# A change to a kernel

A Trainium2 kernel in raw Bass. Each change is traced through the code before it is run; then its result is given, and at the end why.

## The inputs

The reference program's inputs, by name, type and shape:

~~~text
x: float32 [2, 1024, 256]
cond_1024: float32 [2, 256]
L0_cond_weight: float32 [256, 256]
L0_ffn_W_in: float32 [256, 1024]
L0_ffn_b_in: float32 [1024]
L0_ffn_W_out: float32 [1024, 256]
L0_ffn_b_out: float32 [256]
L1_cond_W_f: float32 [256, 256]
L1_cond_b_f: float32 [256]
L1_cond_W_i: float32 [256, 256]
L1_cond_b_i: float32 [256]
L1_cond_W_h: float32 [256, 256]
L1_cond_b_h: float32 [256]
L1_ffn_gate_weight: float32 [8, 256]
L1_ffn_shared_gate_up: float32 [1876, 256]
L1_ffn_shared_down: float32 [256, 938]
L1_ffn_experts_gate_up: float32 [8, 1876, 256]
L1_ffn_experts_down: float32 [8, 256, 938]
~~~

## The kernel

This version passes the check below. Parts that the changes do not touch are left out, as marked.

~~~python
import concourse.bass as bass
from concourse import mybir
from contextlib import ExitStack
F32 = mybir.dt.float32
F16 = mybir.dt.float16
BF16 = mybir.dt.bfloat16
I32 = mybir.dt.int32
U32 = mybir.dt.uint32
ALU = mybir.AluOpType
ACT = mybir.ActivationFunctionType
AX = mybir.AxisListType
ABSMAX = bass.bass_isa.ReduceOp.absmax
P = 128
BATCH, SEQ, D = 2, 1024, 256
TOK = BATCH * SEQ
DC = D // P
FF = 1024
FC = FF // P
E = 8
TOPK = 2
I = 938
IC = -(-I // P)
HALF = I // 2
PAIRS = 2 * DC
DU = IC * D // PAIRS
PAIR = I + DU
SHIFT = PAIR
EW = PAIRS * PAIR
BANK = 512
BLK = 512
NB = TOK // BLK
PAIRS_H = NB * FC // 2
T = TOK // P
JT = TOPK * TOK // P + E
KT = T + JT
RING = 5
ROUTED = (T - 1) // RING
LAST = (KT - 1) // RING
assert 1 + ROUTED * RING == T and 1 + LAST * RING == KT
ROW = D + 4
INV, WGT, DST = D, D + 1, D + 2
SLOTS = (JT + 1) * P
OUTR = TOK + P
SHARED_SLOT = E - 1
ROUND = 1.5 * 2.0 ** 23
ROUND256 = ROUND * 256
EPS = 1e-8
TINY = 1e-30
TOP = 2.0 ** 14
TOP_SUM = 2.0 ** 15
UNITS = 2 * PAIRS
STEP_UNITS = {2: range(0, 3), 3: range(3, 6), 4: range(6, UNITS)}
BESIDE = {6: [(0, 0)], 7: [(0, 1)], 9: [(0, 2)], 10: [(0, 3)], 11: [(0, 4), (1, 0)], 12: [(1, 1)], 13: [(1, 2)],
          14: [(1, 3)], 15: [(1, 4)]}
FIRST_LATE = 2
SPLIT_TO = ROUTED + E - FIRST_LATE
SENDS = {9 + n: range(8 * n, 8 * n + 8) for n in range(4)}
TURN = (6, 7)
LOGITS, CHOOSE, PLACE = 6, 8, 9
LOGIT_BANKS = (2, 1)
def adaln_ffn_moe(nc, x_t, cond_t, cond_w, w_in_t, w_out, bias, rec_w, gate_w, experts, out):
    moved = nc.dram_tensor("moved_rows", (SLOTS, ROW), F32, kind="Internal").ap()
    ctx = ExitStack()
    with ctx:
        def sb(name, shape, dt=F32):
            return ctx.enter_context(nc.sbuf_tensor(name, shape, dt))
        def sem(name):
            return ctx.enter_context(nc.semaphore(name))
        W = sb("weight_slots", [P, SHIFT + E * EW])
        Wh = W[:].bitcast(F16)
        def chunks(ap, c):
            return ap.rearrange("p (c n) -> p c n", c=c)
        def raw(e):
            return e * EW + SHIFT
        NX = DC * TOK
# ... lines 76 to 83 left out
        wout = chunks(W[:, at:at + FC * D], FC)
# ... lines 85 to 92 left out
        def hid(b, f):
            g = raw(5) - FC * TOK + (b * FC + f) * BLK
            return W[:, g:g + BLK]
        def hid_pair(m):
            g = raw(5) - FC * TOK + 2 * m * BLK
            return W[:, g:g + 2 * BLK]
        def hid_halves(m):
            g = raw(5) - FC * TOK + 2 * (m - 2) * BLK
            return Wh[:, 2 * g:2 * g + 4 * BLK].rearrange("p (q h n) -> p q h n", q=2, h=2)
        assert raw(5) - FC * TOK - 4 * BLK >= raw(1) + 2 * FC * D
        def gsum(b, c):
            g = at + b * BLK // SEQ * (T // BATCH * ROW) + (b % (SEQ // BLK) * DC + c) * BLK
            return W[:, g:g + BLK]
# ... lines 106 to 109 left out
        rt = chunks(W[:, a5:a5 + 8 * P], 8)
        top = W[:, a5 + 8 * P:a5 + 9 * P].rearrange("p (t n) -> p t n", t=T)
# ... lines 112 to 129 left out
        before = sb("before", [P, P], BF16)
        ones = sb("ones", [P, P], BF16)
        notfirst = sb("notfirst", [P, E, T])
        wstat = sb("wstat", [P, 8, FC])
        amax = sb("amax", [P, 44])
        sc = sb("sc", [P, 8])
        wtop = sb("wtop", [P, 4])
# ... lines 137 to 155 left out
        wscale = sb("wscale", [P, 2])
# ... lines 157 to 173 left out
        ps = ctx.enter_context(nc.psum_tensor("ps", [P, 8 * BANK], F32))
        def bank(b, a=0, n=BANK):
            return ps[:, b * BANK + a:b * BANK + a + n]
        def unit_views(slot, n):
            a = slot * EW + (n // 2 * PAIR + n % 2 * I)
            w = (I, DU)[n % 2]
            return W[:, bass.ds(a + SHIFT, w)], Wh[:, bass.ds(a * 2, w)], Wh[:, bass.ds(a * 2 + w, w)]
        ld_cond = sem("ld_cond")
        ld_bias = sem("ld_bias")
        ld_small = sem("ld_small")
        ld_win = sem("ld_win")
        ld_wout = sem("ld_wout")
# ... lines 186 to 203 left out
        wstat_ready = sem("wstat_ready")
# ... lines 205 to 217 left out
        wtop_part = sem("wtop_part")
# ... lines 219 to 236 left out
        rows_ready = sem("rows_ready")
        logits_done = sem("logits_done")
        logits_kept = sem("logits_kept")
        shifted = sem("shifted")
        exp_done = sem("exp_done")
        chosen_ready = sem("chosen_ready")
        rank_done = sem("rank_done")
        ranks_kept = sem("ranks_kept")
        route_ready = sem("route_ready")
        weight_set = sem("weight_set")
        sent = sem("sent")
        owner_ready = sem("owner_ready")
        max_step = sem("max_step")
# ... lines 250 to 254 left out
        high_done = sem("high_done")
        low_done = sem("low_done")
        split_done = sem("split_done")
        xT_raw = sem("xT_raw")
        xT_ready = sem("xT_ready")
# ... lines 260 to 262 left out
        silu_ready = sem("silu_ready")
# ... lines 264 to 275 left out
        added = sem("added")
# ... lines 277 to 283 left out
        def _(sp):
# ... lines 285 to 289 left out
            sp.dma_start(win_raw, w_in_t).then_inc(ld_win, 16)
            sp.dma_start(bia[:], bias).then_inc(ld_bias, 16)
            sp.dma_start(wout, w_out).then_inc(ld_wout, 16)
            sp.dma_start(W[:, raw(SHARED_SLOT):raw(SHARED_SLOT) + EW], experts[E]).then_inc(ld_shared, 16)
            sp.dma_start(recw, rec_w).then_inc(ld_small, 16)
# ... lines 295 to 298 left out
            def load_expert(e):
                sp.dma_start(W[:, raw(e):raw(e) + EW], experts[e]).then_inc(ld_exp[e], 16)
# ... lines 301 to 308 left out
            def load_x(j, u):
                sp.dma_start(xin[:, u, :], moved[bass.ds(j * P, P), :]).then_inc(xin_ready[u], 16)
            def load_late(e):
                if e > FIRST_LATE:
                    sp.wait_ge(ld_late, 16 * (e - FIRST_LATE))
                sp.dma_start(W[:, raw(e):raw(e) + EW], experts[e]).then_inc(ld_late, 16)
            sp.wait_ge(hid_ready, BATCH * DC)
# ... lines 316 to 319 left out
            for j in range(RING):
                load_x(j, j)
            sp.wait_ge(xT_ready, T)
            sp.wait_ge(meta_ready, T)
            load_late(4)
            sp.wait_ge(owner_ready, 1)
            for j in range(RING, 3 * RING):
                sp.wait_ge(xT_ready, T + j - RING + 1)
                sp.wait_ge(meta_ready, T + j - RING + 1)
                load_x(j, j % RING)
# ... lines 330 to 347 left out
        def _(pool):
            G = nc.gpsimd
# ... lines 350 to 392 left out
            pool.wait_ge(wtop_part, 1)
            G.partition_all_reduce(wtop[:, 1:2], wtop[:, 0:1], P, ABSMAX).then_inc(wtop_all, 1)
            def full_max(v):
                pool.wait_ge(wmax_part, v + 1)
                pool.sem_inc(max_turn, 1)
                G.partition_all_reduce(all_max[:], own_max[:], P, ABSMAX).then_inc(wmax_all, 1)
# ... lines 399 to 405 left out
            full_max(0)
            def shared_high(units):
                pool.wait_ge(wscale_ready, 1)
                for n in units:
                    src, hi, _ = unit_views(SHARED_SLOT, n)
                    pool.wait_ge(low_done, n + 1)
                    G.tensor_scalar(hi, src, wscale[:, n % 2:n % 2 + 1], 0.0, ALU.mult, ALU.add).then_inc(high_done, 1)
            for n in range(1, NB * DC + 1):
                b, c = divmod(n - 1, DC)
# ... lines 415 to 424 left out
            def add(i, u):
                G.tensor_copy(idx[:, u:u + 1].bitcast(I32), dst[:, bass.ds(i, 1)]).then_inc(idx_ready, 1)
                pool.wait_ge(y_ready, i + 1)
                pool.wait_ge(added, (i + 2) * 16)
                pool.wait_ge(idx_ready, i + 1)
                pool.sem_inc(add_turn, 1)
                G.indirect_dma_start(out, bass.IndirectOffsetOnAxis(ap=idx[:, u:u + 1], axis=0), yb[:, u, :],
                                     None, compute_op=ALU.add).then_inc(added, 16)
            for k in range(T):
                if k == 2:
# ... lines 435 to 445 left out
                for n in SENDS.get(k, ()):
# ... lines 447 to 451 left out
                    G.indirect_dma_start(moved, bass.IndirectOffsetOnAxis(ap=slot_of[:, choice, t:t + 1], axis=0),
                                         rows[:, t, :], None).then_inc(sent, 16)
            for steps, splits in (((ROUTED, SPLIT_TO), True), ((SPLIT_TO, LAST), False)):
                with pool.Fori(*steps) as q:
# ... lines 456 to 462 left out
        def _(act):
            A = nc.scalar.activation
# ... lines 465 to 479 left out
                    act.wait_ge(wint_done, 2 * c + half + 1)
                    A(win_q[:, c, half * BANK:(half + 1) * BANK], bank(2 * c + half), ACT.Copy).then_inc(win_ready, 1)
            act.wait_ge(gsc_ready, 1)
            for b in range(NB):
                t = slice(b * BLK, (b + 1) * BLK)
                A(x0[:, :, t], x0[:, :, t], ACT.Identity, bias=big[:, 0:1], scale=sc[:, 2:3]).then_inc(xround, 1)
            for g in range(NB * FC):
                b, f = divmod(g, FC)
                act.wait_ge(mm1_done, g + 1)
                A(hid(b, f), bank((g + 4) % 8), ACT.Gelu, bias=b_in[:, f:f + 1],
                  scale=gsc[:, f:f + 1]).then_inc(gelu_done, 1)
            act.wait_ge(hsc_ready, 1)
            for m in range(PAIRS_H + 2):
# ... lines 493 to 500 left out
            def gates(n):
                b, c = divmod(n, DC)
                t = slice(b * BLK, (b + 1) * BLK)
                act.wait_ge(rec_done, n + 1)
                a = 3 * (n % 2)
                A(fgate[:, c, t], bank(a), ACT.Sigmoid, bias=b_rec[:, 0, c:c + 1])
                A(igate[:, c, t], bank(a + 1), ACT.Sigmoid, bias=b_rec[:, 1, c:c + 1])
                A(cand[:, c, t], bank(a + 2), ACT.Identity, bias=b_rec[:, 2, c:c + 1]).then_inc(gates_done, 1)
# ... lines 509 to 515 left out
            def drain_rows(t0):
                for t in range(t0, t0 + 4):
                    act.wait_ge(rowt_done, t0 + 4)
                    if t >= 4:
                        act.wait_ge(rows_ready, t - 3)
                    A(hrow[:, t % 4, :], bank(t // 2 % 2, t % 2 * D, D), ACT.Copy).then_inc(rows_raw, 1)
            drain_rows(0)
            drain_rows(4)
            gate_ps = ps[:, 0:2 * BANK].rearrange("p (b n) -> p b n", b=2)[:, :, 0:HALF]
            def silu_of(k, first=False):
                act.wait_ge(g_done, k + 1)
                act.wait_ge(meta_ready, k + 1)
                if not first:
                    act.wait_ge(h_ready, k)
                A(silu, gate_ps, ACT.Silu, scale=gup_inv[:, bass.ds(k, 1)]).then_inc(silu_ready, 1)
            def sum_h(k):
                act.wait_ge(h_ready, k + 1)
                A(work[:, 0:I], h, ACT.Abs, accum_out=h_inv[:, 0:1]).then_inc(h_summed, 1)
            def drain_y(i, u):
                act.wait_ge(d_done, i + 1)
                act.wait_ge(yscale_ready, i + 1)
                A(yb[:, u, :], bank(6, 0, D), ACT.Copy, scale=y_scale[:, bass.ds(i, 1)]).then_inc(y_ready, 1)
            def drain_x(k):
                act.wait_ge(xT_raw, k + 1)
                A(xT[:].rearrange("p s c t -> p (s c t)"), bank(7, 0, D).bitcast(F16), ACT.Copy).then_inc(xT_ready, 1)
            def high_h(k):
                act.wait_ge(t_done, k + 1)
                A(h_T[:, 0].rearrange("p c t -> p (c t)"), ps[:, 4 * BANK:6 * BANK], ACT.Copy).then_inc(hT_high, 1)
            def norm_h(k):
                act.wait_ge(h_step, k * 2 + 2)
                A(hn[:, 0:I], h, ACT.Copy, scale=h_inv[:, 2:3]).then_inc(hn_ready, 1)
            def high_halves(e, units):
                v = e + 1
                act.wait_ge(wscale_ready, v + 1)
                for n in units:
                    src, hi, _ = unit_views(e, n)
                    act.wait_ge(low_done, v * UNITS + (n + 1))
                    A(hi, src, ACT.Copy, scale=wscale[:, n % 2:n % 2 + 1]).then_inc(high_done, 1)
            drain_x(0)
            for u in range(4):
                act.wait_ge(stored[u], 16 * T // 4)
            for k in range(T):
                silu_of(k, k == 0)
                if k in TURN:
                    drain_rows(T // 2 + 4 * TURN.index(k))
                drain_x(k + 1)
                sum_h(k)
                if k == CHOOSE:
                    act.wait_ge(shifted, 1)
                    A(rt[:, 1, :], rt[:, 0, :], ACT.Exp).then_inc(exp_done, 1)
                if k >= 2:
                    if k >= 2 + RING:
                        act.wait_ge(added, (k + 1 - RING) * 16 + 16)
                    drain_y(k - 2, (k - 2) % RING)
                if k >= 1:
                    high_h(k - 1)
                if k == 0:
                    act.wait_ge(consts, 11)
                norm_h(k)
                for e, step in BESIDE.get(k, ()):
                    if step >= 2:
                        high_halves(e, STEP_UNITS[step])
            for steps, splits in (((ROUTED, SPLIT_TO), True), ((SPLIT_TO, LAST), False)):
                with act.Fori(*steps) as q:
                    for u in range(RING):
                        k = q * RING + (u + 1)
                        silu_of(k)
                        drain_x(q * RING + (u + 2))
                        sum_h(k)
                        act.wait_ge(added, (q * RING + (u + 3 - RING)) * 16)
                        drain_y(q * RING + (u - 1), (u - 1) % RING)
                        high_h(q * RING + u)
                        norm_h(k)
                        if splits and u >= 2:
                            high_halves(q - (ROUTED - FIRST_LATE), STEP_UNITS[u])
            act.wait_ge(added, 16 * (KT - RING + 1))
            drain_y(KT - 2, (KT - 2) % RING)
            high_h(KT - 1)
            act.wait_ge(added, 16 * (KT - RING + 2))
            drain_y(KT - 1, (KT - 1) % RING)
        @block.vector
        def _(dve):
            steps = [0]
            def then(ins):
                steps[0] += 1
                ins.then_inc(dve_step, 1)
                dve.wait_ge(dve_step, steps[0])
            V = nc.vector
            dve.wait_ge(ld_cond, 32)
# ... lines 605 to 612 left out
            V.reciprocal(dinv[:], dinv[:]).then_inc(dinv_ready, 1)
            def weight_scale(w, a):
                then(V.tensor_reduce(wstat[:, a, :], w, AX.X, ALU.max, apply_absolute_value=True))
                then(V.tensor_scalar(wstat[:, a, :], wstat[:, a, :], EPS, None, ALU.max))
                then(V.reciprocal(wstat[:, a + 1, :], wstat[:, a, :]))
                V.tensor_scalar(wstat[:, a + 2, :], wstat[:, a + 1, :], 127.0, None, ALU.mult)
                return V.tensor_scalar(wstat[:, a + 3, :], wstat[:, a, :], 1.0 / 127.0, None, ALU.mult)
# ... lines 620 to 625 left out
            then(V.tensor_scalar(win_raw, win_raw, ROUND + 127.0, ROUND - 128.0, ALU.min, ALU.max))
            V.tensor_scalar(win_raw, win_raw, ROUND, None, ALU.subtract).then_inc(winq_ready, 1)
            n = 0
            for b in range(NB):
                for c in range(DC):
                    n += 1
                    dve.wait_ge(x0_ready, n)
                    ins = V.tensor_reduce(amax[:, n - 1:n], x0[:, c, b * BLK:(b + 1) * BLK], AX.X, ALU.max,
                                          apply_absolute_value=True)
                    if n == 2:
                        dve.wait_ge(ld_wout, 16)
                        weight_scale(wout, 4).then_inc(wstat_ready, 1)
                        dve.wait_ge(wstat_ready, 1)
                        V.tensor_reduce(wtop[:, 0:1], wstat[:, 7, :], AX.X, ALU.max).then_inc(wtop_part, 1)
            then(ins)
            V.tensor_reduce(amax[:, 8:9], amax[:, 0:8], AX.X, ALU.max).then_inc(xmax_part, 1)
            dve.wait_ge(xmax_all, 1)
            then(V.tensor_scalar(sc[:, 0:1], amax[:, 9:10], EPS, None, ALU.max))
            then(V.reciprocal(sc[:, 1:2], sc[:, 0:1]))
            V.tensor_scalar(sc[:, 2:3], sc[:, 1:2], 32767.0, None, ALU.mult)
            then(V.tensor_scalar(sc[:, 3:4], sc[:, 0:1], 1.0 / 32767.0, None, ALU.mult))
            V.tensor_scalar(gsc[:], wstat[:, 3, :], sc[:, 3:4], None, ALU.mult).then_inc(gsc_ready, 1)
            for b in range(NB):
                t = slice(b * BLK, (b + 1) * BLK)
# ... lines 650 to 653 left out
                V.scalar_tensor_tensor(xq[:, 1, :, t], x0[:, :, t], ROUND, xq[:, 0, :, t], ALU.subtract,
                                       ALU.subtract).then_inc(xq_ready, 1)
            def maxima(slot, half):
                pairs = W[:, bass.ds(raw(slot) + half * 2 * PAIR, 2 * PAIR)].rearrange("p (q n) -> p q n", q=2)
                V.tensor_reduce(part_max[:, 0, half:half + 1], pairs[:, :, 0:I], AX.XY, ALU.max,
                                apply_absolute_value=True)
                V.tensor_reduce(part_max[:, 1, half:half + 1], pairs[:, :, I:PAIR], AX.XY, ALU.max,
                                apply_absolute_value=True).then_inc(max_step, 1)
            def own_maximum(v):
                dve.wait_ge(max_step, v * 2 + 2)
                V.tensor_reduce(own_max[:], part_max[:], AX.X, ALU.max).then_inc(wmax_part, 1)
            def weight_scales(v):
                dve.wait_ge(wmax_all, v + 1)
                col = bass.ds(v, 1)
                V.tensor_scalar(winv[:, :, col], all_max[:].unsqueeze(2), TINY, 1.0 / TOP, ALU.max, ALU.mult)
                V.tensor_scalar(winv_now[:], all_max[:], TINY, 1.0 / TOP, ALU.max, ALU.mult).then_inc(winv_ready, 1)
                dve.wait_ge(winv_ready, v + 1)
                V.reciprocal(wscale[:], winv_now[:]).then_inc(wscale_ready, 1)
                dve.wait_ge(wscale_ready, v + 1)
            for n in range(NB * FC):
                b, f = divmod(n, FC)
                dve.wait_ge(gelu_done, n + 1)
                ins = V.tensor_reduce(amax[:, 10 + n:11 + n], hid(b, f), AX.X, ALU.max,
                                      apply_absolute_value=True)
            then(ins)
            V.tensor_reduce(amax[:, 42:43], amax[:, 10:42], AX.X, ALU.max).then_inc(hmax_part, 1)
            dve.wait_ge(hmax_all, 1)
            then(V.tensor_scalar(sc[:, 5:6], amax[:, 43:44], EPS, None, ALU.max))
            then(V.reciprocal(sc[:, 6:7], sc[:, 5:6]))
            V.tensor_scalar(sc[:, 7:8], sc[:, 5:6], 1.0 / 32767.0, None, ALU.mult)
            V.tensor_scalar(sc[:, 4:5], sc[:, 6:7], 32767.0, None, ALU.mult).then_inc(hsc_ready, 1)
            dve.wait_ge(hsc_ready, 1)
            dve.wait_ge(wtop_all, 1)
            V.tensor_scalar(wtop[:, 3:4], wtop[:, 1:2], 2.0, sc[:, 7:8], ALU.mult, ALU.mult)
            then(V.reciprocal(wtop[:, 2:3], wtop[:, 1:2]))
            V.tensor_scalar(wsf[:], wstat[:, 7, :], wtop[:, 2:3], 0.5, ALU.mult, ALU.mult).then_inc(wsf_ready, 1)
            def split_hidden(m):
                if m < PAIRS_H:
                    dve.wait_ge(hround, m + 1)
                    V.tensor_scalar(hid_pair(m), hid_pair(m), ROUND + 32767.0, ROUND - 32768.0, ALU.min, ALU.max)\
                        .then_inc(hclamp, 1)
                if m >= 2:
                    dve.wait_ge(hhigh, m - 1)
                    halves = hid_halves(m - 2)
                    V.tensor_tensor(halves[:, :, 1, :], hid_pair(m - 2).rearrange("p (q n) -> p q n", q=2),
                                    halves[:, :, 0, :], ALU.subtract).then_inc(hq_ready, 1)
            def drain_x1(b):
                dve.wait_ge(xb_ready, DC)
                for c in range(DC):
                    g = DC * b + c
                    t = slice(b * BLK, (b + 1) * BLK)
                    dve.wait_ge(mm2_done, g + 1)
                    V.scalar_tensor_tensor(x1[:, c, t], bank(g), wtop[:, 3:4], x1[:, c, t], ALU.mult, ALU.add)\
                        .then_inc(x1_ready, 1)
            def low_halves(slot, v, units):
                for n in units:
                    src, hi, lo = unit_views(slot, n)
                    dve.wait_ge(high_done, v * UNITS + (n + 1))
                    V.scalar_tensor_tensor(lo, src, wscale[:, n % 2:n % 2 + 1], hi, ALU.mult, ALU.subtract)\
                        .then_inc(low_done, 1)
                if n == UNITS - 1:
                    dve.wait_ge(low_done, v * UNITS + (UNITS + 2))
                    dve.sem_inc(split_done, 1)
            def weight_step(e, step):
                if step < 2:
                    maxima(e, step)
                    if step == 1:
                        own_maximum(e + 1)
                else:
                    low_halves(e, e + 1, STEP_UNITS[step])
            dve.sem_inc(low_done, 2)
            for m in range(PAIRS_H + 2):
                split_hidden(m)
                if m >= FC and m % (FC // 2) == 2:
                    drain_x1(m // (FC // 2) - 2)
            drain_x1(NB - 2)
# ... lines 730 to 734 left out
            def gate_sum(b, c):
                t = slice(b * BLK, (b + 1) * BLK)
                n = DC * b + c + 1
                dve.wait_ge(gates_done, n)
                then(V.scalar_tensor_tensor(gsum(b, c), fgate[:, c, t], EPS, igate[:, c, t], ALU.add, ALU.add))
                V.reciprocal(gsum(b, c), gsum(b, c)).then_inc(inv_ready, 1)
            def recur(bb, c):
                t = slice(bb * SEQ, (bb + 1) * SEQ)
                dve.wait_ge(decay_ready, DC * (bb + 1) * (SEQ // BLK))
                f = fgate[:, c, t]
                V.tensor_tensor_scan(hT[:, c, t], f, f, cond[:, c, bb:bb + 1], ALU.mult, ALU.bypass)
                dve.wait_ge(info_ready, DC * (bb + 1) * (SEQ // BLK))
                suffix = cand[:, c, t]
                then(V.tensor_tensor_scan(suffix[:, ::-1], f[:, ::-1], f[:, ::-1], 1.0, ALU.mult, ALU.bypass))
                i = igate[:, c, t]
                then(V.tensor_tensor(i, i, suffix, ALU.mult))
                then(V.tensor_tensor_scan(suffix, i, i, 0.0, ALU.add, ALU.bypass))
                V.tensor_tensor(hT[:, c, t], hT[:, c, t], suffix, ALU.add).then_inc(hid_ready, 1)
            def make_rows(t0):
                dve.wait_ge(rows_raw, t0 + 4)
                then(V.tensor_reduce(rstat[:, 0, :], hrow, AX.X, ALU.max, apply_absolute_value=True))
                then(V.tensor_scalar(rstat[:, 1, :], rstat[:, 0, :], TINY, 1.0 / TOP, ALU.max, ALU.mult))
                then(V.reciprocal(rstat[:, 2, :], rstat[:, 1, :]))
                r = rows[:, t0:t0 + 4, :]
                V.tensor_copy(r[:, :, INV:INV + 1], rstat[:, 1, :].unsqueeze(2))
                V.memset(r[:, :, ROW - 1:ROW], 0.0)
                V.tensor_copy(r[:, :, DST:DST + 1].bitcast(I32), rowid[:, t0:t0 + 4].unsqueeze(2))
                for q in range(4):
                    halves = r[:, q, 0:D].bitcast(F16)
                    ins = V.tensor_scalar(halves[:, 0:D], hrow[:, q, :], rstat[:, 2, q:q + 1], None, ALU.mult)
                then(ins)
                for q in range(4):
                    halves = r[:, q, 0:D].bitcast(F16)
                    V.scalar_tensor_tensor(halves[:, D:2 * D], hrow[:, q, :], rstat[:, 2, q:q + 1], halves[:, 0:D],
                                           ALU.mult, ALU.subtract).then_inc(rows_ready, 1)
            def keep_logits(half):
                dve.wait_ge(logits_done, half + 1)
                V.tensor_copy(rt[:, 7, half * P // 2:(half + 1) * P // 2], bank(LOGIT_BANKS[half], 0, P // 2)).then_inc(logits_kept, 1)
                dve.wait_ge(logits_kept, half + 1)
            def take_shared_meta(k):
                dve.wait_ge(rows_ready, k + 1)
                V.tensor_tensor(gup_inv[:, k:k + 1], rows[:, k, INV:INV + 1], winv[:, 0, 0:1], ALU.mult)
                V.tensor_copy(out_wgt[:, k:k + 1], winv[:, 1, 0:1])
                V.tensor_copy(dst[:, k:k + 1], rowid[:, k:k + 1]).then_inc(meta_ready, 1)
# ... lines 779 to 793 left out
            make_rows(4)
            def te(i):
                return rt[:, i, :].rearrange("p (t e) -> p t e", e=E)
            def per_tile(i):
                return r1[:, i, :].unsqueeze(2).to_broadcast([P, T, E])
            def choose():
                logits = te(7)
                then(V.tensor_reduce(r1[:, 0, :], logits, AX.X, ALU.max))
                V.tensor_tensor(te(0), logits, per_tile(0), ALU.subtract).then_inc(shifted, 1)
                dve.wait_ge(exp_done, 1)
                then(V.tensor_reduce(r1[:, 1, :], te(1), AX.X, ALU.add))
                then(V.reciprocal(r1[:, 2, :], r1[:, 1, :]))
                then(V.tensor_tensor(te(2), te(1), per_tile(2), ALU.mult))
                for t in range(T):
                    ins = V.max(top[:, t, :], te(2)[:, t, :])
                then(ins)
                for t in range(T):
                    ins = V.max_index(topi[:, t, :], top[:, t, :], te(2)[:, t, :])
                then(ins)
                V.tensor_copy(topf[:], topi[:, :, 0:TOPK].rearrange("p t k -> p k t"))
                then(V.tensor_tensor(r1[:, 3, :], top[:, :, 0], top[:, :, 1], ALU.add))
                then(V.tensor_scalar(r1[:, 3, :], r1[:, 3, :], EPS, None, ALU.add))
                then(V.reciprocal(r1[:, 4, :], r1[:, 3, :]))
                V.tensor_tensor(r1[:, 5, :], top[:, :, 1], r1[:, 4, :], ALU.mult)
                V.tensor_tensor(r1[:, 6, :], top[:, :, 0], r1[:, 4, :], ALU.mult)
                experts_row = iota_f[:, 0:E].unsqueeze(1).to_broadcast([P, T, E])
                for k in range(TOPK):
                    ins = V.tensor_tensor(te(3 + k), experts_row, topf[:, k, :].unsqueeze(2).to_broadcast([P, T, E]),
                                          ALU.is_equal)
                then(ins)
                V.tensor_tensor(chosen[:], te(3), te(4), ALU.add).then_inc(chosen_ready, 1)
            def keep_ranks():
                dve.wait_ge(rank_done, 1)
                V.tensor_copy(te(7), bank(0, 0, P).rearrange("p (t e) -> p t e", e=E))
                V.tensor_copy(rt[:, 5, :].rearrange("p (e t) -> p e t", e=E),
                              bank(0, P, P).rearrange("p (t e) -> p e t", e=E)).then_inc(ranks_kept, 1)
                dve.wait_ge(ranks_kept, 1)
            def place():
                et = rt[:, 5, :].rearrange("p (e t) -> p e t", e=E)
                then(V.tensor_tensor_scan(rt[:, 6, :], notfirst.rearrange("p e t -> p (e t)"), rt[:, 5, :], 0.0,
                                          ALU.mult, ALU.add))
                count = rt[:, 6, :].rearrange("p (e t) -> p e t", e=E)
                then(V.tensor_scalar(r8[:, 0, :], count[:, :, T - 1], 1.0 / P, 0.5 - 0.5 / P, ALU.mult, ALU.add))
                then(V.tensor_scalar(r8[:, 1, :], r8[:, 0, :], ROUND, ROUND, ALU.add, ALU.subtract))
                then(V.tensor_scalar(r8[:, 2, :], r8[:, 1, :], 1.0, None, ALU.max))
                then(V.tensor_tensor_scan(r8[:, 3, :], r8[:, 2, :], r8[:, 2, :], 0.0, ALU.add, ALU.bypass))
                then(V.tensor_tensor(r8[:, 4, :], r8[:, 3, :], r8[:, 2, :], ALU.subtract))
                then(V.tensor_scalar(r8[:, 5, :], r8[:, 4, :], float(P), None, ALU.mult))
                then(V.tensor_tensor(rt[:, 5, :], rt[:, 6, :], rt[:, 5, :], ALU.subtract))
                then(V.tensor_tensor(te(7), te(7), et.rearrange("p e t -> p t e"), ALU.add))
                then(V.tensor_tensor(te(7), te(7), r8[:, 5, :].unsqueeze(1).to_broadcast([P, T, E]), ALU.add))
                for k in range(TOPK):
                    then(V.tensor_tensor(te(3 + k), te(3 + k), te(7), ALU.mult))
                    then(V.tensor_reduce(topf[:, k, :], te(3 + k), AX.X, ALU.add))
                V.tensor_copy(slot_of[:], topf[:])
                V.tensor_copy(rows[:, :, WGT:WGT + 1], r1[:, 6, :].unsqueeze(2)).then_inc(route_ready, 1)
                then(V.tensor_tensor(owner_f, r8[0:1, 3, :].unsqueeze(1).to_broadcast([1, JT + 1, E]),
                                     iota_f[0:1, :].unsqueeze(2).to_broadcast([1, JT + 1, E]), ALU.is_le))
                then(V.tensor_reduce(owner_r[:], owner_f, AX.X, ALU.add))
                then(V.tensor_scalar(owner_r[:], owner_r[:], E - 1.0, None, ALU.min))
                V.tensor_scalar(tile_v[0:1, T:KT + 1], owner_r[:], 1.0, None, ALU.add)
                V.tensor_scalar(tile_at[0:1, T:KT + 1], owner_r[:], 2.0 * EW, None, ALU.mult).then_inc(owner_ready, 1)
            up_ps = ps[:, 2 * BANK:4 * BANK].rearrange("p (b n) -> p b n", b=2)[:, :, 0:HALF]
            def times_up(k, first=False):
                dve.wait_ge(u_done, k + 1)
                dve.wait_ge(silu_ready, k + 1)
                if not first:
                    dve.wait_ge(hn_ready, k)
                V.tensor_tensor(h.rearrange("p (b n) -> p b n", b=2), silu, up_ps, ALU.mult).then_inc(h_ready, 1)
            def h_scales(k):
                dve.wait_ge(h_summed, k + 1)
                V.tensor_scalar(h_inv[:, 1:2], h_inv[:, 0:1], TINY, 1.0 / TOP_SUM, ALU.max, ALU.mult)\
                    .then_inc(h_step, 1)
                dve.wait_ge(h_step, k * 2 + 1)
                V.reciprocal(h_inv[:, 2:3], h_inv[:, 1:2]).then_inc(h_step, 1)
                one = bass.ds(k, 1)
                V.scalar_tensor_tensor(y_scale[:, one], h_inv[:, 1:2], gup_inv[:, one], out_wgt[:, one], ALU.mult,
                                       ALU.mult).then_inc(yscale_ready, 1)
            def take_meta(k, u, loaded, v):
                dve.wait_ge(*loaded)
                one = bass.ds(k, 1)
                V.tensor_tensor(gup_inv[:, one], xin[:, u, INV:INV + 1], winv[:, 0, bass.ds(v, 1)], ALU.mult)
                V.tensor_tensor(out_wgt[:, one], xin[:, u, WGT:WGT + 1], winv[:, 1, bass.ds(v, 1)], ALU.mult)
                V.tensor_copy(dst[:, one], xin[:, u, DST:DST + 1].bitcast(I32)).then_inc(meta_ready, 1)
            def low_h(k):
                dve.wait_ge(hT_high, k + 1)
                V.tensor_tensor(h_T[:, 1].rearrange("p c t -> p (c t)"), ps[:, 4 * BANK:6 * BANK],
                                h_T[:, 0].rearrange("p c t -> p (c t)"), ALU.subtract).then_inc(hT_low, 1)
            def scales_of(k):
                return dve.value_load(tile_v[0:1, bass.ds(k, 1)], min_val=0, max_val=E)
            for k in range(T):
# ... lines 885 to 891 left out
                if k < 4:
                    gate_sum(2 + k // 2, k % 2)
                elif k < 6:
                    recur(1, k - 4)
                if k in TURN:
                    make_rows(T // 2 + 4 * TURN.index(k))
                if k == CHOOSE:
                    choose()
                beside = BESIDE.get(k, ())
                for e, step in beside:
                    if step < 2:
                        if step == 0:
                            dve.wait_ge(ld_exp[e], 16)
                        weight_step(e, step)
                    if step == 2:
                        weight_scales(e + 1)
                h_scales(k)
                if k >= 1:
                    low_h(k - 1)
                if k == PLACE:
                    keep_ranks()
                    place()
                for e, step in beside:
                    if step >= 2:
                        weight_step(e, step)
            for steps_, splits in (((ROUTED, SPLIT_TO), True), ((SPLIT_TO, LAST), False)):
                with dve.Fori(*steps_) as q:
                    for u in range(RING):
# ... lines 920 to 925 left out
                        if splits and u < 2:
                            if u == 0:
                                dve.wait_ge(ld_late, (q - (ROUTED - 1)) * 16)
                            weight_step(e, u)
                        if splits and u == 2:
                            weight_scales(q + (FIRST_LATE - ROUTED + 1))
                        h_scales(k)
                        low_h(q * RING + u)
                        if splits and u >= 2:
                            weight_step(e, u)
            low_h(KT - 1)
        @block.tensor
        def _(pe):
            M = nc.tensor.matmul
            pe.wait_ge(condw_ready, BATCH * DC)
            n = 0
# ... lines 942 to 994 left out
            def turn_rows(t0):
                for t in range(t0, t0 + 4):
                    for c in range(DC):
                        ins = nc.tensor.transpose(bank(t // 2 % 2, (t % 2 * DC + c) * P, P),
                                                  hT[:, c, t * P:(t + 1) * P], ident[:])
                    ins.then_inc(rowt_done, 1)
            pe.wait_ge(ld_small, 16 * 2)
            for n in range(NB * DC):
                b, o = divmod(n, DC)
                a = 3 * (n % 2)
                pe.wait_ge(x1_ready, max(DC * (b + 1), a + 3))
                if n >= 2:
                    pe.wait_ge(gates_done, n - 1)
# ... lines 1008 to 1019 left out
            def logits(half):
                for t in range(half * T // 2, (half + 1) * T // 2):
                    for c in range(DC):
                        ins = M(bank(LOGIT_BANKS[half], t % (T // 2) * E, E), hT[:, c, t * P:(t + 1) * P], gatew[:, c, :],
                                start=(c == 0), stop=(c == DC - 1))
                ins.then_inc(logits_done, 1)
# ... lines 1026 to 1031 left out
            def turn_x(row, loaded):
                pe.wait_ge(*loaded)
                halves = row[:, 0:D].bitcast(F16)
                to = bank(7, 0, D).bitcast(F16)
                for q in range(2 * DC):
                    ins = nc.tensor.transpose(to[:, q * P:(q + 1) * P], halves[:, q * P:(q + 1) * P], ident_h[:])
                ins.then_inc(xT_raw, 1)
            def product(which, at):
                for c in range(DC):
                    a = 2 * PAIR * (2 * c + which)
                    for part, low in ((0, 0), (0, 1), (1, 0)):
                        for b in range(2):
                            ins = M(bank(2 * which + b, 0, HALF), xT[:, part, c, :],
                                    Wh[:, bass.ds(at + (a + low * I + b * HALF), HALF)],
                                    start=(c == 0 and part == 0 and low == 0), stop=(c == DC - 1 and part == 1))
                return ins
            def gate(k, at, first=False):
                pe.wait_ge(xT_ready, k + 1)
                if not first:
                    pe.wait_ge(silu_ready, k)
                product(0, at).then_inc(g_done, 1)
            def up(k, at, first=False):
                if not first:
                    pe.wait_ge(h_ready, k)
                product(1, at).then_inc(u_done, 1)
            def down(i, at, first=False):
                pe.wait_ge(hT_low, i + 1)
                if not first:
                    pe.wait_ge(y_ready, i)
                for c in range(IC):
                    a = 2 * (c // 2 * PAIR + I) + c % 2 * D
                    for part, low in ((0, 0), (0, 1), (1, 0)):
                        ins = M(bank(6, 0, D), h_T[:, part, c, :], Wh[:, bass.ds(at + (a + low * DU), D)],
                                start=(c == 0 and part == 0 and low == 0), stop=(c == IC - 1 and part == 1))
                ins.then_inc(d_done, 1)
            def turn_h(i, first=False):
                pe.wait_ge(hn_ready, i + 1)
                if not first:
                    pe.wait_ge(hT_low, i)
                for c in range(IC):
                    ins = nc.tensor.transpose(bank(4, c * P, P), hn[:, c * P:(c + 1) * P], ident[:])
                ins.then_inc(t_done, 1)
            def owner_of(k):
                return pe.value_load(tile_v[0:1, bass.ds(k, 1)], min_val=0, max_val=E)
            def place_of(k):
                return pe.value_load(tile_at[0:1, bass.ds(k, 1)], min_val=0, max_val=2 * SHARED_SLOT * EW)
# ... lines 1078 to 1082 left out
            pe.wait_ge(logits_kept, 1)
            for k in range(T):
                if k - 1 in TURN:
                    pe.wait_ge(rows_raw, T // 2 + 4 * (TURN.index(k - 1) + 1))
                if k - 1 == LOGITS:
                    pe.wait_ge(logits_kept, 2)
                if k - 1 == PLACE:
                    pe.wait_ge(ranks_kept, 1)
                gate(k, shared, k == 0)
                up(k, shared, k == 0)
                if k in TURN:
                    pe.wait_ge(silu_ready, k + 1)
                    pe.wait_ge(hid_ready, BATCH * DC)
                    turn_rows(T // 2 + 4 * TURN.index(k))
                if k == LOGITS:
                    pe.wait_ge(rows_raw, 12)
                    logits(1)
                if k + 1 < T:
                    turn_x(rows[:, k + 1, :], (rows_ready, k + 2))
                else:
                    turn_x(xin[:, 0, :], (xin_ready[0], 16))
                if k >= 2:
                    down(k - 2, shared, k == 2)
                if k >= 1:
                    turn_h(k - 1, k == 1)
                if k == PLACE:
                    pe.wait_ge(silu_ready, k + 1)
                    pe.wait_ge(chosen_ready, 1)
                    flat = chosen[:].rearrange("p t e -> p (t e)")
                    M(bank(0, 0, P), before[:], flat, start=True, stop=True)
                    M(bank(0, P, P), ones[:], flat, start=True, stop=True).then_inc(rank_done, 1)
            pe.wait_ge(owner_ready, 1)
            with pe.Fori(ROUTED, LAST) as q:
                for u in range(RING):
                    k = q * RING + (u + 1)
                    if u == 0:
                        v, at = owner_of(k), {0: place_of(k)}
# ... lines 1120 to 1133 left out
def kernel(**inputs):
# ... lines 1135 to 1137 left out
    def part(a, c):
        return np.ascontiguousarray(a.reshape(c, P, -1).transpose(1, 0, 2))
    n = {k: np.asarray(v) for k, v in inputs.items()}
    def expert(gate_up, down):
        gu = part(gate_up.T, DC).reshape(P, PAIRS, I)
        dn = part(np.pad(down.T, ((0, IC * P - I), (0, 0))), IC).reshape(P, PAIRS, DU)
        return np.concatenate([gu, dn], 2).reshape(P, EW)
# ... lines 1145 to 1160 left out
    args = [nc.dram_tensor(f"in_{k}", a.shape, F32, kind="ExternalInput").ap() for k, a in arrays.items()]
    out = nc.dram_tensor("out_rows", (OUTR, D), F32, kind="ExternalOutput").ap()
# ... lines 1163 to 1166 left out
~~~

## The check

Each version is built for the chip and then run in the instruction-level simulator with its race detector on. The run must end, and the outputs must be finite and agree with the reference within bounds. A version can fail by a data race, a semaphore race, a deadlock, NaN or inf, wrong values, a read of memory that it has not written, or a refusal by the build. The simulator fills memory that was never written with NaN and refuses most reads of bytes that still belong to an earlier tile.

## Change 1, to the kernel above

~~~diff
--- before.py
+++ after.py
@@ -50,13 +50,13 @@
 TOP_SUM = 2.0 ** 15
 UNITS = 2 * PAIRS
 STEP_UNITS = {2: range(0, 3), 3: range(3, 6), 4: range(6, UNITS)}
-BESIDE = {6: [(0, 0)], 7: [(0, 1)], 9: [(0, 2)], 10: [(0, 3)], 11: [(0, 4), (1, 0)], 12: [(1, 1)], 13: [(1, 2)],
-          14: [(1, 3)], 15: [(1, 4)]}
+BESIDE = {1: [(0, 0)], 3: [(0, 1)], 8: [(0, 2)], 10: [(0, 3), (1, 0)], 11: [(0, 4), (1, 1)], 12: [(1, 2)],
+          13: [(1, 3)], 14: [(1, 4)]}
 FIRST_LATE = 2
 SPLIT_TO = ROUTED + E - FIRST_LATE
 SENDS = {9 + n: range(8 * n, 8 * n + 8) for n in range(4)}
 TURN = (6, 7)
-LOGITS, CHOOSE, PLACE = 6, 8, 9
+LOGITS, CHOOSE, WEIGH, PLACE = 6, 7, 8, 9
 LOGIT_BANKS = (2, 1)
 def adaln_ffn_moe(nc, x_t, cond_t, cond_w, w_in_t, w_out, bias, rec_w, gate_w, experts, out):
     moved = nc.dram_tensor("moved_rows", (SLOTS, ROW), F32, kind="Internal").ap()
@@ -240,6 +240,7 @@
         shifted = sem("shifted")
         exp_done = sem("exp_done")
         chosen_ready = sem("chosen_ready")
+        top_ready = sem("top_ready")
         rank_done = sem("rank_done")
         ranks_kept = sem("ranks_kept")
         route_ready = sem("route_ready")
@@ -483,6 +484,7 @@
             for b in range(NB):
                 t = slice(b * BLK, (b + 1) * BLK)
                 A(x0[:, :, t], x0[:, :, t], ACT.Identity, bias=big[:, 0:1], scale=sc[:, 2:3]).then_inc(xround, 1)
+            act.wait_ge(ld_bias, 16)
             for g in range(NB * FC):
                 b, f = divmod(g, FC)
                 act.wait_ge(mm1_done, g + 1)
@@ -575,19 +577,16 @@
                 for e, step in BESIDE.get(k, ()):
                     if step >= 2:
                         high_halves(e, STEP_UNITS[step])
-            for steps, splits in (((ROUTED, SPLIT_TO), True), ((SPLIT_TO, LAST), False)):
-                with act.Fori(*steps) as q:
-                    for u in range(RING):
-                        k = q * RING + (u + 1)
-                        silu_of(k)
-                        drain_x(q * RING + (u + 2))
-                        sum_h(k)
-                        act.wait_ge(added, (q * RING + (u + 3 - RING)) * 16)
-                        drain_y(q * RING + (u - 1), (u - 1) % RING)
-                        high_h(q * RING + u)
-                        norm_h(k)
-                        if splits and u >= 2:
-                            high_halves(q - (ROUTED - FIRST_LATE), STEP_UNITS[u])
+            with act.Fori(ROUTED, LAST) as q:
+                for u in range(RING):
+                    k = q * RING + (u + 1)
+                    silu_of(k)
+                    drain_x(q * RING + (u + 2))
+                    sum_h(k)
+                    act.wait_ge(added, (q * RING + (u + 3 - RING)) * 16)
+                    drain_y(q * RING + (u - 1), (u - 1) % RING)
+                    high_h(q * RING + u)
+                    norm_h(k)
             act.wait_ge(added, 16 * (KT - RING + 1))
             drain_y(KT - 2, (KT - 2) % RING)
             high_h(KT - 1)
@@ -632,11 +631,6 @@
                     dve.wait_ge(x0_ready, n)
                     ins = V.tensor_reduce(amax[:, n - 1:n], x0[:, c, b * BLK:(b + 1) * BLK], AX.X, ALU.max,
                                           apply_absolute_value=True)
-                    if n == 2:
-                        dve.wait_ge(ld_wout, 16)
-                        weight_scale(wout, 4).then_inc(wstat_ready, 1)
-                        dve.wait_ge(wstat_ready, 1)
-                        V.tensor_reduce(wtop[:, 0:1], wstat[:, 7, :], AX.X, ALU.max).then_inc(wtop_part, 1)
             then(ins)
             V.tensor_reduce(amax[:, 8:9], amax[:, 0:8], AX.X, ALU.max).then_inc(xmax_part, 1)
             dve.wait_ge(xmax_all, 1)
@@ -670,6 +664,10 @@
                 dve.wait_ge(winv_ready, v + 1)
                 V.reciprocal(wscale[:], winv_now[:]).then_inc(wscale_ready, 1)
                 dve.wait_ge(wscale_ready, v + 1)
+            dve.wait_ge(ld_wout, 16)
+            weight_scale(wout, 4).then_inc(wstat_ready, 1)
+            dve.wait_ge(wstat_ready, 1)
+            V.tensor_reduce(wtop[:, 0:1], wstat[:, 7, :], AX.X, ALU.max).then_inc(wtop_part, 1)
             for n in range(NB * FC):
                 b, f = divmod(n, FC)
                 dve.wait_ge(gelu_done, n + 1)
@@ -705,22 +703,25 @@
                     dve.wait_ge(mm2_done, g + 1)
                     V.scalar_tensor_tensor(x1[:, c, t], bank(g), wtop[:, 3:4], x1[:, c, t], ALU.mult, ALU.add)\
                         .then_inc(x1_ready, 1)
-            def low_halves(slot, v, units):
+            def low_halves(slot, v, units, high=False):
                 for n in units:
                     src, hi, lo = unit_views(slot, n)
+                    if high:
+                        dve.wait_ge(low_done, v * UNITS + (n + 1))
+                        V.tensor_scalar(hi, src, wscale[:, n % 2:n % 2 + 1], None, ALU.mult).then_inc(high_done, 1)
                     dve.wait_ge(high_done, v * UNITS + (n + 1))
                     V.scalar_tensor_tensor(lo, src, wscale[:, n % 2:n % 2 + 1], hi, ALU.mult, ALU.subtract)\
                         .then_inc(low_done, 1)
                 if n == UNITS - 1:
                     dve.wait_ge(low_done, v * UNITS + (UNITS + 2))
                     dve.sem_inc(split_done, 1)
-            def weight_step(e, step):
+            def weight_step(e, step, high=False):
                 if step < 2:
                     maxima(e, step)
                     if step == 1:
                         own_maximum(e + 1)
                 else:
-                    low_halves(e, e + 1, STEP_UNITS[step])
+                    low_halves(e, e + 1, STEP_UNITS[step], high)
             dve.sem_inc(low_done, 2)
             for m in range(PAIRS_H + 2):
                 split_hidden(m)
@@ -805,8 +806,9 @@
                 then(V.reciprocal(r1[:, 2, :], r1[:, 1, :]))
                 then(V.tensor_tensor(te(2), te(1), per_tile(2), ALU.mult))
                 for t in range(T):
-                    ins = V.max(top[:, t, :], te(2)[:, t, :])
-                then(ins)
+                    V.max(top[:, t, :], te(2)[:, t, :]).then_inc(top_ready, 1)
+            def weigh():
+                dve.wait_ge(top_ready, T)
                 for t in range(T):
                     ins = V.max_index(topi[:, t, :], top[:, t, :], te(2)[:, t, :])
                 then(ins)
@@ -824,9 +826,9 @@
                 V.tensor_tensor(chosen[:], te(3), te(4), ALU.add).then_inc(chosen_ready, 1)
             def keep_ranks():
                 dve.wait_ge(rank_done, 1)
-                V.tensor_copy(te(7), bank(0, 0, P).rearrange("p (t e) -> p t e", e=E))
+                V.tensor_copy(te(7), bank(7, D, P).rearrange("p (t e) -> p t e", e=E))
                 V.tensor_copy(rt[:, 5, :].rearrange("p (e t) -> p e t", e=E),
-                              bank(0, P, P).rearrange("p (t e) -> p e t", e=E)).then_inc(ranks_kept, 1)
+                              bank(7, D + P, P).rearrange("p (t e) -> p e t", e=E)).then_inc(ranks_kept, 1)
                 dve.wait_ge(ranks_kept, 1)
             def place():
                 et = rt[:, 5, :].rearrange("p (e t) -> p e t", e=E)
@@ -895,8 +897,6 @@
                     recur(1, k - 4)
                 if k in TURN:
                     make_rows(T // 2 + 4 * TURN.index(k))
-                if k == CHOOSE:
-                    choose()
                 beside = BESIDE.get(k, ())
                 for e, step in beside:
                     if step < 2:
@@ -908,6 +908,10 @@
                 h_scales(k)
                 if k >= 1:
                     low_h(k - 1)
+                if k == CHOOSE:
+                    choose()
+                if k == WEIGH:
+                    weigh()
                 if k == PLACE:
                     keep_ranks()
                     place()
@@ -932,7 +936,7 @@
                         h_scales(k)
                         low_h(q * RING + u)
                         if splits and u >= 2:
-                            weight_step(e, u)
+                            weight_step(e, u, high=True)
             low_h(KT - 1)
         @block.tensor
         def _(pe):
@@ -1086,8 +1090,6 @@
                     pe.wait_ge(rows_raw, T // 2 + 4 * (TURN.index(k - 1) + 1))
                 if k - 1 == LOGITS:
                     pe.wait_ge(logits_kept, 2)
-                if k - 1 == PLACE:
-                    pe.wait_ge(ranks_kept, 1)
                 gate(k, shared, k == 0)
                 up(k, shared, k == 0)
                 if k in TURN:
@@ -1097,6 +1099,8 @@
                 if k == LOGITS:
                     pe.wait_ge(rows_raw, 12)
                     logits(1)
+                if k - 1 == PLACE:
+                    pe.wait_ge(ranks_kept, 1)
                 if k + 1 < T:
                     turn_x(rows[:, k + 1, :], (rows_ready, k + 2))
                 else:
@@ -1106,11 +1110,11 @@
                 if k >= 1:
                     turn_h(k - 1, k == 1)
                 if k == PLACE:
-                    pe.wait_ge(silu_ready, k + 1)
+                    pe.wait_ge(xT_ready, k + 2)
                     pe.wait_ge(chosen_ready, 1)
                     flat = chosen[:].rearrange("p t e -> p (t e)")
-                    M(bank(0, 0, P), before[:], flat, start=True, stop=True)
-                    M(bank(0, P, P), ones[:], flat, start=True, stop=True).then_inc(rank_done, 1)
+                    M(bank(7, D, P), before[:], flat, start=True, stop=True)
+                    M(bank(7, D + P, P), ones[:], flat, start=True, stop=True).then_inc(rank_done, 1)
             pe.wait_ge(owner_ready, 1)
             with pe.Fori(ROUTED, LAST) as q:
                 for u in range(RING):
~~~

### Trace

1. The hunks, in diff order.
 - BESIDE is rescheduled, CHOOSE moves 8 to 7, and WEIGH=8 is new.
 - New semaphore `top_ready`.
 - ACT waits `ld_bias` 16 before the Gelu loop.
 - ACT's two Fori loops become one, and its late `high_halves` is dropped.
 - DVE's `weight_scale(wout, 4)` and the `wtop` maximum move from n == 2 to before the hidden-maximum loop.
 - `low_halves`/`weight_step` gain `high`, so DVE writes `hi` itself.
 - `choose` is cut in two at the `V.max` loop; `weigh` takes the rest.
 - Ranks move from bank 0 columns 0..255 to bank 7 columns 256..511, in both PE and DVE.
 - DVE calls `choose()` after `h_scales` and `low_h`, then `weigh()` at k=8.
 - The late loop passes `high=True`.
 - PE's `ranks_kept` wait moves from before `gate` to before `turn_x`. Before the rank matmuls, `silu_ready` k+1 becomes `xT_ready` k+2.

2. Constants: T=16, JT=40, KT=56, ROUTED=3, LAST=11, SPLIT_TO=9, UNITS=8. Expert 0 now has steps at k=1,3,8,10,11 and expert 1 at 10,11,12,13,14. Does `part_max` or `own_max` get overwritten early? `own_maximum(1)` at k=3 waits `max_step` 4. `weight_scales(1)` at k=8 waits `wmax_all` 2, so the Pool has consumed `own_max` before `own_maximum(2)` at k=11. `wscale` is rewritten at k=12 by `weight_scales(2)`. Expert 0's last `low_halves` at k=11 waits `high_done` 16, so ACT's last read of `wscale` is complete. These close.

3. Is expert 0 loaded by k=1? DVE has `dve.wait_ge(ld_exp[e], 16)` at step 0, so the read is ordered. Whether SP issues that load without needing a later DVE step depends on lines 301 to 308, which are left out. The Pool's place for `full_max(1)` is also left out.

4. `ld_bias`: SP issues one bias DMA before `wout`, raising it by 16. The added ACT wait only adds order.

5. Moved `wout` statistics: the `ld_wout` wait travels with them, and `wstat_ready` and `wtop_part` are still raised once each. The scratch columns are 4..7 of `wstat`, while `gsc` reads column 3, so they are disjoint. DVE now waits `xmax_all` before raising `wtop_part`. Whether the Pool's x reduction precedes `pool.wait_ge(wtop_part, 1)` is in left-out lines, as is any other engine's wait on `wstat_ready`. This stays open.

6. DVE high halves, v=e+1. Unit n writes columns that unit n-2 used as source, because SHIFT is PAIR. The wait is `low_done >= 8v + n + 1`. With the initial 2, that value is reached once low n-2 has landed: for v=3, n=0 the value is 25, and 2+24=26 already stands; for n=7 it is 32, meaning six units done. The `lo` instruction then waits `high_done` 8v+n+1, which covers the same-engine read of `hi` that the Trainium skill's Vector page says DRAIN does not make safe. The operands are SBUF fp32 in, fp16 out, with a pointer scalar, which is legal. ACT no longer raises `high_done` in the late loop, so counts match. The merged ACT Fori(3, 11) covers the same q.

7. Bank 7 ranks: `turn_x` uses `bank(7, 0, D)`, 1 KiB, and ranks take columns 256..511. Does ACT's `drain_x` read bank 7 during the rank matmuls? At k=9 PE waits `xT_ready` 11, which is `drain_x(10)`, the drain of the `turn_x` just issued. At k=10 the next `turn_x` follows `ranks_kept` 1. So the bank has one engine at a time. The first `start=True` result is complete before the second clears the bits, and neither accumulates afterwards. Bank 0 no longer needs the wait. This closes.

8. `choose` and `weigh`: sixteen `V.max` raise `top_ready` to 16, and `weigh` waits T=16 before `max_index` reads `top`. `te(2)` was completed by `then`. PE's `chosen_ready` wait is at k=9, and `weigh` runs at DVE k=8. The data order is sound if `choose` itself completes.

9. Can `choose` at k=7 complete? DVE's order in trip 7 is now `h_scales(7)`, `low_h(6)`, `choose()`. `choose` issues `V.tensor_tensor(te(0), logits, per_tile(0), ALU.subtract).then_inc(shifted, 1)`, the only printed source of `shifted`. ACT's trip 7 runs `silu_of(7)`, `drain_rows(12)`, `drain_x(8)`, `sum_h(7)`, then, since k == CHOOSE, `act.wait_ge(shifted, 1)` and the Exp. After that come `drain_y(5)` and only then `high_h(6)`.

10. What does `low_h(6)` need? `dve.wait_ge(hT_high, k + 1)` with k=6, so 7. `hT_high` is raised once per `high_h`. By the end of ACT trip 6 the calls are `high_h(0)` to `high_h(5)`, giving 6. The seventh is `high_h(6)` in trip 7, behind the `shifted` wait. Could `hT_high` be higher from elsewhere? A surplus count would let `low_h` read `h_T[:, 0]` before ACT wrote it, so the count pairs one for one with the calls.

11. Does anything let ACT past `shifted`? `shifted` is raised only after `low_h(6)` passes on the same DVE stream. DVE holds at `hT_high` 7; ACT holds at `shifted` 1. Each engine has one instruction stream, so neither can skip ahead. In the earlier order `choose()` stood before `h_scales(k)` and `low_h(k-1)`, with no dependence on `high_h` of the same trip; the DVE call moved, while ACT's block stayed before `high_h`.

12. Would `h_scales(7)` block first? It needs `h_summed` 8, raised by `sum_h(7)`, which is ahead of ACT's wait, so it passes. `sum_h(7)` needs `h_ready` 8 from `times_up(7)`, earlier in DVE's trip. The cycle is therefore reached at k=7 on every schedule that gets that far. PE then also stops: `turn_h(7)` needs `hT_low` 7.

13. Weighing: the cycle between `dve.wait_ge(hT_high, 7)` and `act.wait_ge(shifted, 1)` rests wholly on printed lines and is schedule independent. The open orders in steps 3 and 5 could only bring an earlier hang, of the same class. The bank 7 move and the DVE high halves are ordered. The forecast is a deadlock in trip 7 of the shared-expert loop.

Verdict before the run: it deadlocks (chance of passing: 3 in 100).

### Result

The version deadlocked.

~~~text
DeadlockException: Deadlock detected!
simulate(): machine quiescent with 18 timeline(s) still parked — deadlock:
  core 0 I-108: parked on SemWait { wait: SyncWait { sync_type: semaphore, id: 167, ant_name: Some("sent"), wait_mode: sem_ge_imm, wait_value: Some(512), wait_reg: None }, receive_overhead_ns: 0 }
  core 0 I-1262: parked on SemWait { wait: SyncWait { sync_type: semaphore, id: 159, ant_name: Some("shifted"), wait_mode: sem_ge_imm, wait_value: Some(1), wait_reg: None }, receive_overhead_ns: 8 }
  core 0 I-2200: parked on SemWait { wait: SyncWait { sync_type: semaphore, id: 190, ant_name: Some("hT_high"), wait_mode: sem_ge_imm, wait_value: Some(7), wait_reg: None }, receive_overhead_ns: 7 }
[cut]
~~~

## Trying a fix

Steps 9 to 11 found it: I-1262 is ACT's `shifted` 1, I-2200 DVE's `hT_high` 7. The `sent` 512 wait (I-108) is likely downstream; the message is cut. ACT's Exp block must follow `high_h`, which keeps the moved `choose()`; no other printed call repeats the slip.

~~~diff
--- before.py
+++ after.py
@@ -563,7 +563,4 @@
                 drain_x(k + 1)
                 sum_h(k)
-                if k == CHOOSE:
-                    act.wait_ge(shifted, 1)
-                    A(rt[:, 1, :], rt[:, 0, :], ACT.Exp).then_inc(exp_done, 1)
                 if k >= 2:
                     if k >= 2 + RING:
@@ -575,4 +572,7 @@
                     act.wait_ge(consts, 11)
                 norm_h(k)
+                if k == CHOOSE:
+                    act.wait_ge(shifted, 1)
+                    A(rt[:, 1, :], rt[:, 0, :], ACT.Exp).then_inc(exp_done, 1)
                 for e, step in BESIDE.get(k, ()):
                     if step >= 2:
~~~

In trip 7 `high_h(6)` raises `hT_high` to 7, and `norm_h(7)` needs only `h_scales(7)`, which precedes `choose()`. DVE then raises `shifted`, and ACT answers with `exp_done`. No count changes. The hidden risk lies later: the Pool's left-out place for `full_max(2)` under the new `BESIDE`, the ranks in bank 7 and the late `hi` writes have not run yet. On the printed lines their orders close, so a pass is likely. Chance of passing: 83 in 100.

The patched version passed the check.

The run confirms that the patched version ends and agrees with the reference in this check; it was not run on a chip. The patch cures the cycle and adds no wait. It keeps the change and gives up only the Exp's early place before `drain_y`, `high_h` and `norm_h`. On the printed lines, directly after `high_h(k - 1)` would also serve; that was not run. The try's "likely" for I-108 guesses at its left-out wait. Its "On the printed lines their orders close" does not hold for `full_max`, whose place in the Pool's stream is left out; only the passing run speaks for that order.

## Why change 1 failed

The deciding order is in the code: ACT and DVE each run one in-order stream, and here each wait sits ahead of the increment that the other engine needs. Before the change `choose()` stood ahead of `h_scales(k)` and `low_h(k - 1)`, so ACT's early block was safe. A chip would likely hang too (not run), since the Trainium skill's page on debugging hangs lists an unsatisfiable set of semaphore waits as a cause.

The trace in hindsight. The forecast was right; steps 9 to 11 decided it.

Step 12 is false about where PE stops: "PE then also stops: `turn_h(7)` needs `hT_low` 7". `turn_h(7)` belongs to trip 8, and there `down(6)` comes first with `pe.wait_ge(hT_low, i + 1)`, also 7, so PE parks at `down(6)`. The cycle is unaffected.

Steps 3 and 5 rested on left-out SP and Pool lines and left their orders open. The parked values show that ACT and DVE reached trip 7, and the patched version, which keeps those moves and passes, settles both doubts for this check. Step 13's "could only bring an earlier hang" goes too far: the only printed wait on the result of `full_max(1)` is in `weight_scales(1)` in trip 8, which comes after the cycle. No second fault showed.

To carry over. When a handshake between two in-order engines is moved past another wait on one engine, list both engines' waits and increments in that trip and check that the partner's increment for the crossed wait does not stand behind the handshake, directly or through another engine.
